# A change to a kernel

A Trainium2 kernel in raw Bass. Each change is traced through the code before it is run; then its result is given, and at the end why.

## The inputs

From the reference program:

~~~python
kernel_name = 'mk_gps_d2_gnn_r8_7fe35a'
~~~

The reference program's inputs, by name, type and shape:

~~~text
x: float32 [6250, 256]
src: int32 [100000]
dst: int32 [100000]
L0_gnn_w11: float32 [256, 256]
L0_gnn_b11: float32 [256]
L0_gnn_w12: float32 [256, 256]
L0_gnn_b12: float32 [256]
L0_gnn_w21: float32 [256, 256]
L0_gnn_b21: float32 [256]
L0_gnn_w22: float32 [256, 256]
L0_gnn_b22: float32 [256]
L0_mix_wq: float32 [256, 256]
L0_mix_wk: float32 [256, 256]
L0_mix_wv: float32 [256, 256]
L0_mix_wo: float32 [256, 256]
L0_mix_bo: float32 [256]
L0_mix_ln_k_g: float32 [64]
L0_mix_ln_k_b: float32 [64]
L0_mix_ln_v_g: float32 [64]
L0_mix_ln_v_b: float32 [64]
L0_ffn_weight: float32 [256, 256]
L0_ffn_bias: float32 [256]
L1_gnn_W: float32 [256, 64]
L1_gnn_Wl: float32 [4, 64]
L1_gnn_Wr: float32 [4, 64]
L1_gnn_b: float32 [64]
L1_mix_w_norm1: float32 [256]
L1_mix_w_qkv: float32 [256, 768]
L1_mix_w_out: float32 [256, 256]
L1_mix_b_out: float32 [256]
L1_mix_w_norm2: float32 [256]
L1_ffn_gamma: float32 [256]
L1_ffn_beta: float32 [256]
L1_ffn_Wr: float32 [256, 8]
L1_ffn_br: float32 [8]
L1_ffn_W1: float32 [8, 256, 512]
L1_ffn_b1: float32 [8, 512]
L1_ffn_W2: float32 [8, 512, 256]
L1_ffn_b2: float32 [8, 256]
~~~

## The kernel

This version passes the check below. Parts that the changes do not touch are left out, as marked.

~~~python
from contextlib import ExitStack
import concourse.bass as bass
from concourse import mybir
P = 128
N, D = 6250, 256
E = 100000
EDGE_ROOM = (E + 2 * P - 1) // P * P
TILES = (N + P - 1) // P
TAIL = N - (TILES - 1) * P
NPAD = TILES * P
LANES = 125
COLS = E // LANES
CH = 10
# ... lines 14 to 26 left out
SC = (SLOT_TILES + P - 1) // P
AW = 260
GW = 68
EXPERTS, HID = 8, 512
EX_TILES = ((2 * N + EXPERTS * (P - 1)) // P + 1) // 2 * 2
RING = 8
# ... lines 33 to 48 left out
    def sb(self, name, shape, dt=F32):
        return self.ctx.enter_context(self.nc.sbuf_tensor(f"{self.name}_{name}", shape, dt))
    def ps(self, name, shape=(P, 512), dt=F32):
        return self.ctx.enter_context(self.nc.psum_tensor(f"{self.name}_{name}", list(shape), dt))
    def sem(self, name):
        self.taken.append(self.nc.alloc_semaphore(f"{self.name}_{name}"))
        return self.taken[-1]
# ... lines 56 to 110 left out
def row_to_all(ap, parts=P):
    return ap.partition_broadcast(parts)
def stage_load(nc, m):
    with Stage(nc, "load") as st:
# ... lines 115 to 130 left out
        def _(sp):
# ... lines 132 to 160 left out
            sp.dma_start(m.X[0:TAIL, (TILES - 1) * D:TILES * D], m.x[whole:N, :]).then_inc(x_in, 16)
# ... lines 162 to 170 left out
        def _(pool):
            nc.gpsimd.memset(m.next_i[:, :], NOWHERE).then_inc(next_set, 1)
            nc.gpsimd.memset(m.X[:, (TILES - 1) * D:TILES * D], 0.0).then_inc(x_clear, 1)
# ... lines 174 to 240 left out
def stage_stats(nc, m, name, eps, with_rms=False):
    with Stage(nc, name) as st:
        parts = st.sb("parts", [P, TILES, 6])
        a, b = st.sb("a", [P, TILES]), st.sb("b", [P, TILES])
        var_done, root_done = st.sem("var_done"), st.sem("root_done")
        block = st.block()
        @block.vector
        def _(v):
# ... lines 249 to 265 left out
            v.drain().then_inc(var_done, 1)
            v.wait_ge(root_done, 1)
            nc.vector.reciprocal(m.rstd[:, :], m.rms_out[:, :])
            if with_rms:
# ... lines 270 to 275 left out
                v.drain().then_inc(var_done, 1)
                v.wait_ge(root_done, 2)
                nc.vector.reciprocal(b[:, :], m.rms_out[:, :])
                v.drain()
                nc.vector.tensor_tensor(m.rms_in[:, :], b[:, :], m.rstd[:, :], ALU.mult)
        @block.scalar
        def _(act):
            act.wait_ge(var_done, 1)
            nc.scalar.activation(m.rms_out[:, :], a[:, :], ACT.Sqrt).then_inc(root_done, 1)
            if with_rms:
                act.wait_ge(var_done, 2)
                nc.scalar.activation(m.rms_out[:, :], a[:, :], ACT.Sqrt).then_inc(root_done, 1)
class KeyValueSums:
    W2 = P + 1
    WIDE = 2 * (P + 1) + 2
    def __init__(self, nc, m, st):
        self.nc, self.m = nc, m
        self.xt, self.kn, self.vn = st.sb("kv_xt", [P, D]), st.sb("kv_kn", [P, D]), st.sb("kv_vn", [P, 2, P + 1])
        self.sq, self.mu = st.sb("kv_sq", [P, 2 * D]), st.sb("kv_mu", [P, 16])
        self.s2, self.va, self.rt = (st.sb(f"kv_{n}", [P, 8]) for n in ("s2", "va", "rt"))
# ... lines 296 to 301 left out
    def dve_begin(self, v):
# ... lines 303 to 309 left out
        nc.vector.tensor_tensor(w, w, self.mu[:, :].unsqueeze(2).broadcast_to([P, 16, 64]), ALU.subtract)
        v.drain().then_inc(self.centred, 1)
    def sp_load(self, sp, i):
        if i >= 1:
            sp.wait_ge(self.projected, i)
        sp.dma_start(self.xt[:, :], self.m.xnT[i * P:(i + 1) * P, :]).then_inc(self.xt_in, 16)
# ... lines 316 to 319 left out
    def pe_project(self, pe, i):
# ... lines 321 to 323 left out
        for c in range(2):
            mm = self.nc.tensor.matmul(self.pkv[:, :], self.xt[:, c * P:c * P + P], self.m.wkvT[:, c, :], start=(c == 0),
# ... lines 326 to 332 left out
    def dve_variance(self, v, i):
# ... lines 334 to 339 left out
        nc.vector.tensor_scalar(self.va[:, :], self.s2[:, :], 1.0 / 64, 1e-5, ALU.mult, ALU.add).then_inc(self.root_in, 1)
    def act_root(self, act, i):
# ... lines 342 to 344 left out
        self.nc.scalar.activation(self.rt[:, :], self.va[:, :], ACT.Sqrt).then_inc(self.rooted, 1)
    def dve_norm(self, v, i):
# ... lines 347 to 350 left out
        nc.vector.reciprocal(self.s2[:, :], self.rt[:, :])
# ... lines 352 to 354 left out
        for c in range(2):
            last = nc.vector.tensor_tensor(self.groups(self.vn[:, c, 0:P]), self.groups(self.pkv[:, D + c * P:D + c * P + P]),
                                           r[:, 4 + 2 * c:6 + 2 * c, :], ALU.mult)
        last.then_inc(self.kn_made, 1)
# ... lines 359 to 374 left out
class MixMatrix:
# ... lines 376 to 394 left out
    def pe_rows(self, pe):
        pe.wait_ge(self.spread_made, 1)
        for c in range(2):
            mm = self.nc.tensor.matmul(self.pv[:, c * P:c * P + P], self.spread[:, c * P:c * P + P], self.m.ident[:, :], start=True, stop=True)
# ... lines 399 to 423 left out
    def act_keep(self, act):
        act.wait_ge(self.u_done, 1)
        for c in range(2):
            self.nc.scalar.copy(self.u[c][:, :], self.pu[:, c * D:c * D + D])
# ... lines 428 to 435 left out
    def act_matrix(self, act):
        act.wait_ge(self.m_done, 1)
        for k in range(2):
            self.nc.scalar.copy(self.m.mixM[:, k, :], self.pu[:, k * D:k * D + D])
# ... lines 440 to 448 left out
def bins_of_histogram(nc, v, t, hist, base):
# ... lines 450 to 458 left out
    nc.vector.tensor_tensor(start[:, :], ends[:, :], tot[:, :], ALU.subtract)
# ... lines 460 to 462 left out
    for j in range(CH):
# ... lines 464 to 484 left out
class OrderedBins:
# ... lines 486 to 494 left out
    def pe_order(self, pe):
        nc, m = self.nc, self.m
        pe.wait_ge(self.keyed_made, 1)
        for k, t in enumerate((self.keyed, self.tiles)):
            tr = nc.tensor.transpose(self.ps[0:TILES, k * P:k * P + P], t[:, :], m.ident[:, :])
# ... lines 500 to 509 left out
    def dve_tables(self, v, t, off_i, bin_f, bin_i, bin_out):
# ... lines 511 to 525 left out
        nc.vector.tensor_tensor(self.first[:, :], self.ps[:, TILES:2 * TILES], self.tiles[:, :], ALU.subtract)
# ... lines 527 to 539 left out
        nc.vector.tensor_tensor(self.inside[:, :, :], self.inside[:, :, :], cmp[:, :, :], ALU.subtract)
# ... lines 541 to 545 left out
        nc.vector.tensor_copy(bin_i[:, :], bin_f[:, :]).then_inc(bin_out, 1)
# ... lines 547 to 554 left out
def slot_tables(nc, m, v, t, off_i, end, bin_f, bin_i, bin_out, left, step):
# ... lines 556 to 558 left out
    if step == 0:
# ... lines 560 to 564 left out
        nc.vector.tensor_tensor(below[:, :], a[:, :], below[:, :], ALU.subtract)
# ... lines 566 to 568 left out
    elif step == 1:
# ... lines 570 to 576 left out
        nc.vector.tensor_copy(bin_i[:, :], off[:, :]).then_inc(bin_out, 1)
# ... lines 578 to 590 left out
def one_hot_of_chunk(nc, m, to, c, key):
    bins = m.iota_row[0:LANES, 0:TILES].unsqueeze(1).broadcast_to([LANES, CH, TILES])
    k = cols(key, c * CH, CH).unsqueeze(2).broadcast_to([LANES, CH, TILES])
    return nc.vector.tensor_tensor(to[:, :, :], k, bins, ALU.is_equal)
class Ranking:
    def __init__(self, nc, m, st, key, base, run):
        self.nc, self.m, self.key, self.base, self.run = nc, m, key, base, run
        self.oh = [st.sb(f"rank_oh{s}", [LANES, CH, TILES], BF16) for s in range(2)]
        self.at = st.sb("at", [LANES, CH, TILES])
        self.oh_made, self.before, self.counted, self.after = (
            st.sem(s) for s in ("oh_made", "before", "counted", "after"))
# ... lines 602 to 628 left out
    def dve_rank(self, v, c, s):
# ... lines 630 to 632 left out
        self.nc.vector.tensor_reduce(cols(self.key, c * CH, CH), self.at[:, :, :], X_AXIS, ALU.add)
        v.drain()
class Scatter:
# ... lines 636 to 639 left out
    def columns(self, pool, first, count):
# ... lines 641 to 649 left out
                pool.indirect_dma_start(self.m.edges[self.which].rearrange("(e a) -> e a", a=1),
                                        bass.IndirectOffsetOnAxis(ap=self.idx[:, s, k:k + 1], axis=0),
                                        self.pay[:, s, k:k + 1], None).then_inc(self.sent[s], 16)
        in_twos(pool, count // 8, batch)
        for s in range(2):
# ... lines 655 to 661 stand in the diff
        bin_i = st.sb("bin_i", [P, SC], I32)
        oh = [st.sb(f"oh{k}", [LANES, CH, TILES], BF16) for k in range(RING3)]
        tables = (*(st.sb(n, [P, TILES]) for n in ("tot", "a", "b", "start", "below")), st.sb("ti", [P, TILES], I32),
                  st.sb("off", [P, SC]), st.sb("cmp", [P, SC, TILES]))
        raw, part = (st.sb(n, [P, SC, P], I32) for n in ("raw", "part"))
        loc, nbr = (st.sb(n, [P, SC, P]) for n in ("loc", "nbr"))
        key_i = part[:, :, :].rearrange("p c n -> p (c n)")[0:LANES, 0:COLS]
        down = nbr[:, :, :].rearrange("p c n -> p (c n)")[0:LANES, 0:COLS - 1]
# ... lines 670 to 676 stand in the diff
        ranking, scatter = Ranking(nc, m, st, key, base, tr[0]), Scatter(nc, m, st, 0, rank_i)
        ordered = OrderedBins(nc, m, st)
        (hot_made, hot_used, hist_done, wrong_made, wrong_sum, known, ranked, off_made, slots_ready, slots_turned, var_done,
         root_done, xn_made, xn_turned, rx_made, xt_made) = (st.sem(n) for n in (
             "hot_made", "hot_used", "hist_done", "wrong_made", "wrong_sum", "known", "ranked", "off_made", "slots_ready",
             "slots_turned", "var_done", "root_done", "xn_made", "xn_turned", "rx_made", "xt_made"))
        as_is, bin_out, bin_stored, bin_in, sorted_in = (st.sem(n) for n in ("as_is", "bin_out", "bin_stored", "bin_in", "sorted_in"))
        out_rx, out_xt = st.sems("out_rx"), st.sems("out_xt")
# ... lines 685 to 688 left out
        def _(v):
            nc.vector.tensor_scalar(key_i, m.packed[:, :], BITS + 7, None, ALU.logical_shift_right)
            v.drain()
            nc.vector.tensor_copy(m.key[:, :], key_i)
            v.drain()
            nc.vector.tensor_scalar(key_i, m.packed[:, :], NOWHERE, 7, ALU.bitwise_and, ALU.logical_shift_right)
# ... lines 695 to 700 stand in the diff
                one_hot_of_chunk(nc, m, oh[c % RING3], c, key).then_inc(hot_made, 1)
            nc.vector.tensor_scalar(m.next_i[:, :], m.next_i[:, :], 7, None, ALU.logical_shift_right)
            nc.vector.tensor_tensor(down, key[:, 0:COLS - 1], key[:, 1:COLS], ALU.is_gt)
            v.drain()
            nc.vector.tensor_copy(wrong[:, 0:1], m.next_i[:, :])
            nc.vector.tensor_reduce(wrong[:, 1:2], down, X_AXIS, ALU.add)
            v.drain()
            nc.vector.tensor_tensor(wrong[:, 2:3], key[:, COLS - 1:COLS], wrong[:, 0:1], ALU.is_gt)
# ... lines 709 to 713 left out
            ordered.dve_tables(v, tables, off_i, bin_f, bin_i, bin_out)
            nc.vector.tensor_scalar(va[0:1, 0:1], hist[0:1, CT:CT + 1], 1.0, None, ALU.min)
            v.drain()
            nc.vector.tensor_copy(m.unsorted[:, :], va[0:1, 0:1])
            v.drain().then_inc(known, 1)
            v.wait_ge(known, 1)
            with v.If(v.value_load(m.unsorted[0:1, 0:1], min_val=0, max_val=1) != 0):
                ranking.dve_one_hot(v, t_v, 0, 0)
                def chunk(c, s):
                    ranking.dve_read(v, t_v, c)
                    ranking.dve_rank(v, c, s)
                    if not (isinstance(c, int) and c == CHUNKS - 1):
# ... lines 726 to 728 left out
                with v.Fori(1, CHUNKS // 2 - 1) as q:
                    chunk(q * 2, 0)
                    chunk(q * 2 + 1, 1)
                chunk(CHUNKS - 2, 0)
                chunk(CHUNKS - 1, 1)
# ... lines 734 to 754 stand in the diff
            v.drain()
            nc.vector.tensor_copy(loc[:, :, :], part[:, :, :])
            v.drain()
            nc.vector.tensor_scalar(part[:, :, :], raw[:, :, :], BITS, None, ALU.logical_shift_right)
            for c in range(SC):
                nc.vector.tensor_scalar(loc[:, c, :], loc[:, c, :], bin_f2[:, c:c + 1], None, ALU.add)
# ... lines 761 to 778 stand in the diff
                nc.vector.tensor_copy(t[:, 512:SC * P], tr[2 * k + 1][:, 0:SC * P - 512])
        @block.gpsimd
        def _(pool):
            pool.wait_ge(as_is, 16)
            pool.wait_ge(known, 1)
            with pool.If(pool.value_load(m.unsorted[0:1, 0:1], min_val=0, max_val=1) != 0):
                pool.wait_ge(ranked, 1)
                scatter.columns(pool, 0, COLS)
            pool.wait_ge(off_made, 1)
            for k in range(SC):
                pool.indirect_dma_start(raw[:, k, :], None, m.edges[0].rearrange("(r c) -> r c", c=P),
                                        bass.IndirectOffsetOnAxis(ap=off_i[:, k:k + 1], axis=1)).then_inc(sorted_in, 16)
        @block.tensor
        def _(pe):
# ... lines 793 to 806 stand in the diff
                ranking.pe_begin(pe, t_t)
                def chunk(c, s):
                    ranking.pe_rest(pe, t_t, c, s)
                    if not (isinstance(c, int) and c == CHUNKS - 1):
                        ranking.pe_lanes_above(pe, t_t, c + 1, 1 - s)
                chunk(0, 0)
                chunk(1, 1)
                with pe.Fori(1, CHUNKS // 2 - 1) as q:
                    chunk(q * 2, 0)
                    chunk(q * 2 + 1, 1)
                chunk(CHUNKS - 2, 0)
# ... lines 818 to 861 stand in the diff
            sp.wait_ge(bin_in, 16)
def stage_slots(nc, m):
    with Stage(nc, "slots") as st:
        raw = st.sb("raw", [P, SC, P], I32)
        part = st.sb("part", [P, SC, P], I32)
        loc, nbr, past = st.sb("loc", [P, SC, P]), st.sb("nbr", [P, SC, P]), st.sb("past", [P, SC, P])
        pt = [st.ps(f"pt{k}") for k in range(4)]
        sorted_in, slots_ready, turned, bin_in = (st.sem(s) for s in ("sorted_in", "slots_ready", "turned", "bin_in"))
# ... lines 870 to 877 left out
        def _(sp):
            sp.dma_start(m.bin_row[:, :], m.bin_dram[1].rearrange("(a c) -> a c", a=1)).then_inc(bin_in, 16)
            sp.wait_ge(bin_in, 16)
        @block.vector
        def _(v):
# ... lines 883 to 895 left out
            for k, t in enumerate((m.LOC, m.GI)):
                nc.vector.tensor_copy(t[:, 0:512], pt[2 * k][:, :])
                nc.vector.tensor_copy(t[:, 512:SC * P], pt[2 * k + 1][:, 0:SC * P - 512])
        @block.tensor
        def _(pe):
            pe.wait_ge(slots_ready, 1)
            for k, t in enumerate((loc, nbr)):
                for c in range(SC):
                    nc.tensor.transpose(pt[2 * k + c // 4][:, (c % 4) * P:(c % 4 + 1) * P], t[:, c, :], m.ident[:, :])
            pe.drain().then_inc(turned, 1)
class GroupRanks:
    def __init__(self, nc, m, st, bank):
        self.nc, self.m = nc, m
        self.ge, self.rows = st.sb("ge", [LANES, GC, TILES], BF16), st.sb("rows", [LANES, TILES + 1])
        self.scratch = st.sb("picked", [LANES, COLS])
# ... lines 911 to 944 left out
    def dve_pick(self, v, g):
# ... lines 946 to 948 left out
        nc.vector.tensor_tensor(self.step[:, 1:TILES], q[:, 1:TILES], q[:, 0:TILES - 1], ALU.subtract)
# ... lines 950 to 1058 left out
class RunTables:
    def __init__(self, nc, m, st, sums, turns):
# ... lines 1061 to 1076 left out
        self.bin_f, self.bin_i = st.sb("bin_f", [P, SC]), st.sb("bin_i", [P, SC], I32)
        self.sums, self.turns = sums, turns
        (self.q_in, self.cleared, self.here_made, self.summed, self.at_made, self.turned, self.bin_out,
         self.bin_stored) = (st.sem(n) for n in ("q_in", "cleared", "here_made", "here_summed", "at_made", "turned_at",
# ... lines 1081 to 1085 left out
    def sp_end(self, sp):
        sp.wait_ge(self.bin_out, 1)
        sp.dma_start(self.m.bin_dram[1].rearrange("(c p) -> p c", p=P), self.bin_i[:, :],
                     allow_slow_non_contiguous=True).then_inc(self.bin_stored, 16)
        sp.wait_ge(self.bin_stored, 16)
# ... lines 1091 to 1096 left out
    def pe_turn(self, pe):
        pe.wait_ge(self.at_made, 1)
        for k in range(2):
            tr = self.nc.tensor.transpose(self.turns[0:RUNS, k * GROUPS:(k + 1) * GROUPS], self.at[k],
                                          self.m.ident[0:GROUPS, 0:GROUPS])
# ... lines 1102 to 1104 left out
    def dve_step(self, v, i):
# ... lines 1106 to 1109 left out
        if i == 0:
            v.wait_ge(self.q_in, 16)
            nc.vector.tensor_tensor(self.here[:, :], self.upto[:, 0:TILES], self.upto[:, 1:TILES + 1],
                                    ALU.subtract).then_inc(self.here_made, 1)
# ... lines 1114 to 1132 left out
        elif i == 3:
            prefix(nc, v, a, b)
            nc.vector.tensor_tensor(start[:, :], a[:, :], below[:, :], ALU.subtract)
        elif i == 4:
            nc.vector.tensor_tensor(self.to[:, :], self.to[:, :], start[0:GROUPS, :], ALU.add)
            nc.vector.tensor_tensor(self.by[:, :], self.ends[:, :], self.runs[:, :], ALU.subtract)
# ... lines 1139 to 1142 left out
        elif i in (5, 6, 7, 8):
            slot_tables(nc, m, v, self.tables, m.off_i, SRC_END, self.bin_f, self.bin_i, self.bin_out, m.left, i - 5)
        elif 9 <= i < 17:
# ... lines 1146 to 1148 left out
            for k, t in enumerate((self.frm, self.to)):
                nc.vector.tensor_tensor(self.by[:, 0:TILES - 1], t[:, 1:TILES], t[:, 0:TILES - 1], ALU.subtract)
# ... lines 1151 to 1189 left out
class Rounds:
# ... lines 1191 to 1210 left out
    def act_one_hots(self, act, r):
# ... lines 1212 to 1214 left out
        for k in range(RING):
            t = r * RING + k
            nc.scalar.activation(self.S[:, h, k, :], m.iota_row[:, :], ACT.Square, bias=m.LOC[:, t:t + 1], scale=-1.0)
        act.drain()
        half = self.S[:, h, :, :].rearrange("p k n -> p (k n)")
        nc.scalar.activation(half, half, ACT.Relu, bias=m.ones[:, 0:1], scale=-1.0).then_inc(self.s_made, 1)
# ... lines 1221 to 1225 left out
    def pe_sums(self, pe, r, first, last):
        for k in range(first, last):
# ... lines 1228 to 1231 left out
    def dve_starts(self, v, r):
        return [v.snap(b * AW) for b in bins_of_round(self.nc, self.m, DVE, r)]
    def dve_add(self, v, r, k, start):
        v.drain()
        v.wait_ge(self.summed, r * RING + k + 1)
        acc = cols(self.m.ACC, start, D)
        self.nc.vector.tensor_tensor(acc, acc, self.ps[k % self.NB][:, 0:D], ALU.add).then_inc(self.added, 1)
class NodeNet:
# ... lines 1240 to 1246 left out
    def act_take(self, act, u):
# ... lines 1248 to 1251 left out
        self.nc.scalar.copy(self.hs[:, :], cols(self.m.ACC, at, D)).then_inc(self.taken, 1)
# ... lines 1253 to 1259 left out
    def act_turned(self, act, u):
# ... lines 1261 to 1263 left out
        self.nc.scalar.copy(self.ht[:, :], self.ps[:, 0:D]).then_inc(self.ht_made, 1)
# ... lines 1265 to 1410 left out
def stage_conv2(nc, m):
    with Stage(nc, "conv2") as st:
# ... lines 1413 to 1415 left out
        xt, t, a = (m.packed_room[:, k * D:(k + 1) * D].bitcast(F32) for k in range(3))
        xn, xnt = st.sb("xn", [P, D]), st.sb("xnt", [P, D])
        nb22, both = m.b12r, st.sb("both", [P, D])
        six, mv, root, rstd, eps = st.sb("six", [P, 6]), st.sb("mv", [P, 2]), st.sb("root", [P, 1]), st.sb("rstd", [P, 1]), st.sb("eps", [P, 1])
        sort, tables = GroupSort(nc, m, st, sort_bank), RunTables(nc, m, st, out_bank, sort_bank)
        mix = MixMatrix(nc, m, st, net.hs, net.ht, net.h1, (xn, xnt), (ffn_bank, net_bank))
        weights_in, xt_in, var_made, rooted, xn_made, xn_turned, xnt_made, ffn_ps, ffn_read = (
            st.sem(n) for n in ("weights_in", "xt_in", "var_made", "rooted", "xn_made", "xn_turned", "xnt_made", "ffn_ps", "ffn_read"))
# ... lines 1424 to 1431 left out
        def _(sp):
# ... lines 1433 to 1439 left out
            for r in range(LAST + 1):
                if here(g := turn_of(r, 2, GROUPS)):
                    sort.sp_store(sp, g)
                if here(u := turn_of(r, START + 1)):
# ... lines 1444 to 1446 left out
                    sp.dma_start(xt[:, :], m.xnT[bass.ds(at, P), :]).then_inc(xt_in, 16)
# ... lines 1448 to 1450 left out
        def _(act):
            rounds.act_one_hots(act, 0)
            for r in range(LAST + 1):
# ... lines 1454 to 1463 left out
                if here(u := turn_of(r, START + 4)):
                    act.wait_ge(var_made, u + 1)
                    if u >= 1:
                        act.wait_ge(xn_made, u)
                    nc.scalar.activation(root[:, :], mv[:, 1:2], ACT.Sqrt, bias=eps[:, 0:1]).then_inc(rooted, 1)
                if here(u := turn_of(r, START + 5)):
                    act.wait_ge(xn_turned, u + 1)
                    if u >= 1:
                        act.wait_ge(ffn_ps, u)
                    nc.scalar.copy(xnt[:, :], ffn_bank[:, 0:D]).then_inc(xnt_made, 1)
# ... lines 1474 to 1476 left out
        def _(pe):
            def turn_xn(u):
                pe.wait_ge(xn_made, u + 1)
# ... lines 1480 to 1483 left out
                tr.then_inc(xn_turned, 1)
# ... lines 1485 to 1529 left out
        def _(v):
# ... lines 1531 to 1546 left out
            def norm(u):
# ... lines 1548 to 1550 left out
                if u >= 1:
                    v.wait_ge(xn_turned, u)
                v.drain()
                nc.vector.tensor_scalar(xn[:, :], x, mv[:, 0:1], rstd[:, :], ALU.subtract, ALU.mult).then_inc(xn_made, 1)
# ... lines 1555 to 1606 left out
def stage_rms(nc, m):
    with Stage(nc, "rms") as st:
        a, b = st.sb("a", [P, TILES]), st.sb("b", [P, TILES])
        mw1p = st.sb("mw1p", [P, 2])
        var_done, root_done, late = st.sem("var_done"), st.sem("root_done"), st.sem("late")
        block = st.block()
        @block.sync
        def _(sp):
            chunks = lambda w: w.rearrange("(c p) n -> p c n", p=P)
            sp.dma_start(mw1p[:, :], m.mw1.rearrange("(c p) -> p c", p=P), allow_slow_non_contiguous=True).then_inc(late, 16)
# ... lines 1617 to 1619 left out
        def _(v):
# ... lines 1621 to 1632 left out
            v.drain().then_inc(var_done, 1)
            v.wait_ge(root_done, 1)
# ... lines 1635 to 1641 left out
            v.drain().then_inc(var_done, 1)
            v.wait_ge(root_done, 2)
# ... lines 1644 to 1650 left out
        def _(act):
            act.wait_ge(var_done, 1)
            nc.scalar.activation(m.rms_out[:, :], a[:, :], ACT.Sqrt).then_inc(root_done, 1)
            act.wait_ge(var_done, 2)
            nc.scalar.activation(m.rms_out[:, :], a[:, :], ACT.Sqrt).then_inc(root_done, 1)
def stage_attn_kv(nc, m, runs):
    W2 = P + 1
    with Stage(nc, "akv") as st:
        two = lambda n, w: [st.sb(f"{n}{s}", [P, w]) for s in range(2)]
        xr, xt, g, low, ex, kp = two("xr", D), two("xt", D), two("g", 72), two("low", D), two("ex", D), two("kp", D)
        vp = [st.sb(f"vp{s}", [P, 2, W2]) for s in range(2)]
        kv_sum = st.sb("kv_sum", [P, 2 * W2])
        pt, pk, pg = ([st.ps(f"{n}{s}") for s in range(2)] for n in ("pt", "pk", "pg"))
        psum_kv = st.ps("kv")
        xr_made, turned, xt_made, projected, low_made, ex_made, kp_made, vp_made, g_made, used, vones, sums = (
            st.sem(n) for n in ("xr_made", "turned", "xt_made", "projected", "low_made", "ex_made", "kp_made", "vp_made",
                                "g_made", "used", "vones", "sums"))
        out_xt, out_g = st.sems("out_xt"), st.sems("out_g")
# ... lines 1669 to 1671 left out
        def _(v):
# ... lines 1673 to 1675 left out
            def norm(i, s):
# ... lines 1677 to 1679 left out
                nc.vector.tensor_scalar(xr[s][:, :], cols(m.X, i * D, D), cols(m.mean, i, 1), cols(m.rms_in, i, 1),
                                        ALU.subtract, ALU.mult).then_inc(xr_made, 1)
# ... lines 1682 to 1707 left out
        def _(act):
            act.wait_ge(vones, 1)
            def turned_out(i, s):
                act.wait_ge(turned, i + 1)
                if reused(i):
                    act.wait_ge(projected, i - 1)
                    act.wait_ge(out_xt[s], dma_count_before(i, s))
                held(act, ta)
                nc.scalar.copy(xt[s][:, :], pt[s][:, 0:D]).then_inc(xt_made, 1)
            def tile(i, s, rows):
# ... lines 1718 to 1726 left out
                nc.scalar.activation(g[s][:, :], pg[s][:, 0:72], ACT.Copy, scale=cols(m.rms_out, i, 1)).then_inc(g_made, 1)
                nc.scalar.activation(cols(m.EL, i * 4, 4), pg[s][:, 68:72], ACT.Copy, scale=cols(m.rms_out, i, 1))
                nc.scalar.copy(vp[s][:, :, 0:P], pg[s][:, D:2 * D].rearrange("p (c n) -> p c n", c=2)).then_inc(vp_made, 1)
# ... lines 1730 to 1736 left out
        def _(pe):
            nc.tensor.matmul(psum_kv[:, 0:2 * W2], m.ones[:, :], m.zeros[:, 0:2 * W2], start=True, stop=False, skip_group_check=True)
            def turn(i, s):
                pe.wait_ge(xr_made, i + 1)
                if reused(i):
                    pe.wait_ge(xt_made, i - 1)
                held(pe, tt)
                for c in range(2):
                    tr = nc.tensor.transpose(pt[s][:, c * P:c * P + P], xr[s][:, c * P:c * P + P], m.ident[:, :])
                tr.then_inc(turned, 1)
# ... lines 1747 to 1754 left out
            def tile(i, s, rows):
# ... lines 1756 to 1759 left out
                pe.wait_ge(xt_made, i + 1)
# ... lines 1761 to 1782 left out
        def _(sp):
            def tile(i, s, rows):
                sp.wait_ge(xt_made, i + 1)
                held(sp, ts)
                sp.dma_start(m.xrT[bass.ds(i * P, P), :], xt[s][:, :]).then_inc(out_xt[s], 16)
# ... lines 1788 to 1791 left out
            for s in range(2):
                sp.wait_ge(out_xt[s], dma_count(TILES - 1 - s, s))
                sp.wait_ge(out_g[s], dma_count(TILES - 1 - s, s))
class QueriesBeside:
    W = P + 4
    def __init__(self, nc, m, st, bank, out_bank):
# ... lines 1798 to 1800 left out
        self.xt, self.low, self.ex, self.qp, self.o, self.ot, self.h, self.t = (
            st.sb(n, [P, D]) for n in ("xt", "low", "ex", "qp", "o", "ot", "h", "t"))
        self.xb = [st.sb(f"xb{s}", [P, D]) for s in range(2)]
        self.den, self.z, self.shift = st.sb("den", [P, 2, 4]), st.sb("z", [P, 2, 4]), st.sb("shift", [P, TILES])
        self.six, self.mv, self.ms, self.rt, self.eps = (st.sb(n, [P, w]) for n, w in (("six", 6), ("mv", 2), ("ms", 1), ("rt", 1), ("eps", 1)))
        self.q, self.po = bank, out_bank
        (self.weights_in, self.scaled, self.xt_in, self.q_ps, self.ex_made, self.qp_made, self.n_ps, self.o_made, self.t_ps,
         self.ot_made, self.po_ps, self.xn_made, self.h_made, self.ms_made, self.rooted) = (
            st.sem(n) for n in ("weights_in", "scaled", "xt_in", "q_ps", "ex_made", "qp_made", "n_ps", "o_made", "t_ps",
                                "ot_made", "po_ps", "xn_made", "h_made", "ms_made", "rooted"))
    def sp_all(self, sp):
        m = self.m
        chunks = lambda w: w.rearrange("(c p) n -> p c n", p=P)
        sp.dma_start(self.mw1p[:, :], m.mw1.rearrange("(c p) -> p c", p=P), allow_slow_non_contiguous=True).then_inc(self.weights_in, 16)
# ... lines 1815 to 1818 left out
        for i in range(TILES):
            if i >= 1:
                sp.wait_ge(self.q_ps, i)
            sp.dma_start(self.xt[:, :], m.xrT[i * P:(i + 1) * P, :]).then_inc(self.xt_in, 16)
        sp.wait_ge(self.xt_in, TILES * 16)
    def dve_begin(self, v):
# ... lines 1825 to 1830 left out
        v.drain().then_inc(self.scaled, 1)
    def pe_queries(self, pe, i):
        pe.wait_ge(self.xt_in, i * 16 + 16)
        if i == 0:
            pe.wait_ge(self.scaled, 1)
# ... lines 1836 to 1842 left out
    def act_exponents(self, act, i):
# ... lines 1844 to 1848 left out
        self.nc.scalar.activation(self.ex[:, :], self.low[:, :], ACT.Exp, scale=-1.0).then_inc(self.ex_made, 1)
# ... lines 1850 to 1883 left out
    def act_turned(self, act, i):
# ... lines 1885 to 1887 left out
        self.nc.scalar.copy(self.ot[:, :], self.po[:, 0:D]).then_inc(self.ot_made, 1)
# ... lines 1889 to 1893 left out
    def act_norm(self, act, i):
        m = self.m
        if i == 0:
            act.wait_ge(self.scaled, 1)
        if i >= 2:
            act.wait_ge(self.h_made, i - 1)
        self.nc.scalar.activation(self.xb[i % 2][:, :], m.X[:, i * D:(i + 1) * D], ACT.Identity, scale=m.rstd[:, i:i + 1],
                                  bias=self.shift[:, i:i + 1]).then_inc(self.xn_made, 1)
    def dve_biased(self, v, i):
        v.wait_ge(self.xn_made, i + 1)
# ... lines 1904 to 1920 left out
    def act_root(self, act, i):
        act.wait_ge(self.ms_made, i + 1)
        self.nc.scalar.activation(self.rt[:, :], self.ms[:, :], ACT.Sqrt, bias=self.eps[:, 0:1]).then_inc(self.rooted, 1)
# ... lines 1924 to 1932 left out
def stage_gat(nc, m):
    with Stage(nc, "gat") as st:
# ... lines 1935 to 1971 left out
        def _(act):
            for r in range(-DEEP, ROUNDS):
                if here(i := turn_of(r, 6)):
                    asked.act_root(act, i)
                if there(r + 3):
# ... lines 1977 to 1979 left out
                    nc.scalar.copy(flat(ST, (r + 3) % 2), pst[:, :]).then_inc(st_made, 1)
# ... lines 1981 to 1984 left out
                if there(r + 1):
# ... lines 1986 to 1988 left out
                    nc.scalar.copy(flat(S, (r + 1) % 2), flat(SB, (r + 1) % DEEP)).then_inc(s_made, 1)
                if here(i := turn_of(r, 1)):
                    asked.act_norm(act, i)
                if there(r + 4):
# ... lines 1993 to 2000 left out
                    nc.scalar.activation(flat(SB, h), flat(SB, h), ACT.Relu, bias=m.ones[:, 0:1], scale=-1.0).then_inc(sb_made, 1)
                if there(r + 2):
# ... lines 2003 to 2006 left out
                    nc.scalar.activation(M[:, g * RING:(g + 1) * RING, D:AW], lk[:, r % 2, :, :], ACT.Exp).then_inc(e_made, 1)
# ... lines 2008 to 2052 left out
        def _(v):
# ... lines 2054 to 2066 left out
            def add(r, k):
# ... lines 2068 to 2072 left out
                nc.vector.tensor_tensor(acc, acc, ps[k % NB][:, 0:AW], ALU.add).then_inc(added, 1)
            for r in range(-DEEP, ROUNDS):
# ... lines 2075 to 2112 left out
                for q in range(4):
                    if there(r + 1):
                        last = nc.vector.tensor_tensor(Mg[:, :, 64 * q:64 * q + 64], msg[:, g1 * RING:(g1 + 1) * RING, 0:64],
                                                       Mg[:, :, D + q:D + q + 1].broadcast_to([P, RING, 64]), ALU.mult)
                        if q == 3:
                            last.then_inc(m_made, 1)
# ... lines 2119 to 2124 left out
def stage_heads_to_router(nc, m):
    with Stage(nc, "heads") as st:
        GROUP, OS, ES, TS = 7, 8, 4, 4
        rs = st.sb("rs", [P, TILES, 4])
        o, low, ex = st.sb("o", [P, OS, D]), st.sb("low", [P, ES, D]), st.sb("ex", [P, ES, D])
        parts = st.sb("parts", [P, TILES, 6])
        a, b, q, root, shift = (st.sb(n, [P, TILES]) for n in ("a", "b", "q", "root", "shift"))
        t, u, xm, xt = (st.sb(n, [P, TS, D]) for n in ("t", "u", "xm", "xt"))
# ... lines 2133 to 2135 left out
        pt = [st.ps(f"pt{k}") for k in range(2)]
        pl = st.ps("pl")
        o_made, low_made, ex_made, o_read, x_made, var_made, root_made, scaled, t_made, u_made, xm_made = (
            st.sem(n) for n in ("o_made", "low_made", "ex_made", "o_read", "x_made", "var_made", "root_made", "scaled",
                                "t_made", "u_made", "xm_made"))
        turned, xt_made, l_made, zeroed, zero_out = (st.sem(n) for n in ("turned", "xt_made", "l_made", "zeroed", "zero_out"))
# ... lines 2142 to 2146 left out
        def _(v):
# ... lines 2148 to 2166 left out
            def scale_and_shift(g):
# ... lines 2168 to 2171 left out
                nc.vector.scalar_tensor_tensor(out=shift[:, n], in0=m.mean[:, n], scalar=-1.0, in1=m.rstd[:, n],
                                               op0=ALU.mult, op1=ALU.mult).then_inc(scaled, 1)
# ... lines 2174 to 2202 left out
        def _(act):
            for j in range(TILES + 19):
                if there(j - 2):
                    i = j - 2
                    act.wait_ge(o_made, i + 1)
                    nc.scalar.activation(low[:, i % ES, :], o[:, i % OS, :], ACT.Relu, scale=-1.0).then_inc(low_made, 1)
                if there(j - 3):
# ... lines 2210 to 2213 left out
                    nc.scalar.activation(ex[:, i % ES, :], low[:, i % ES, :], ACT.Exp, scale=-1.0).then_inc(ex_made, 1)
# ... lines 2215 to 2219 left out
                if there(j - 16):
                    i = j - 16
                    act.wait_ge(scaled, i // GROUP + 1)
# ... lines 2223 to 2225 left out
                    nc.scalar.activation(t[:, i % TS, :], x_of(i), ACT.Identity, scale=m.rstd[:, i:i + 1],
                                         bias=shift[:, i:i + 1]).then_inc(t_made, 1)
                if there(j - 18):
# ... lines 2229 to 2232 left out
                    nc.scalar.copy(xt[:, i % TS, :], pt[i % 2][:, 0:D]).then_inc(xt_made, 1)
# ... lines 2234 to 2249 left out
        def _(pe):
            for j in range(TILES + 1):
                if there(j):
                    pe.wait_ge(xm_made, j + 1)
                    if j >= 2:
                        pe.wait_ge(xt_made, j - 1)
# ... lines 2256 to 2258 left out
                if there(j - 1):
                    i = j - 1
                    pe.wait_ge(xt_made, i + 1)
# ... lines 2262 to 2431 left out
def stage_experts(nc, m):
    with Stage(nc, "experts") as st:
        two = lambda n, w: [st.sb(f"{n}{s}", [P, w]) for s in range(2)]
        xe, xt, hb, hg, ht, y = two("xe", D), two("xt", D), two("hb", HID), two("hg", HID), two("ht", HID), two("y", D)
        pt, ph, pg, po = ([st.ps(f"{n}{s}") for s in range(2)] for n in ("pt", "ph", "pg", "po"))
        x_in, turned, xt_made, h_ps, hb_made, hg_made, h_turned, ht_made, y_ps, y_made, stored = (
            st.sems("x_in"), *(st.sem(n) for n in ("turned", "xt_made", "h_ps", "hb_made", "hg_made", "h_turned",
# ... lines 2439 to 2467 left out
        def _(pe):
# ... lines 2469 to 2485 left out
            def tile(t, s):
                e_last, e = experts_of(PE, t)
                pe.wait_ge(x_in[s], dma_count(t, s))
                if reused(t):
                    pe.wait_ge(xt_made, t - 1)
# ... lines 2491 to 2496 left out
                pe.wait_ge(xt_made, t + 1)
# ... lines 2498 to 2510 left out
        def _(act):
            def turned_h(t, s):
# ... lines 2513 to 2516 left out
                nc.scalar.copy(ht[s][:, :], pg[s][:, :]).then_inc(ht_made, 1)
            def tile(t, s):
# ... lines 2519 to 2522 left out
                nc.scalar.copy(xt[s][:, :], pt[s][:, 0:D]).then_inc(xt_made, 1)
# ... lines 2524 to 2605 left out
    def sb(name, shape, dt=F32):
        return dense.enter_context(nc.sbuf_tensor(name, shape, dt))
# ... lines 2608 to 2626 left out
    m.parts = sb("parts", [P, TILES * 6])
# ... lines 2628 to 2634 left out
        def sb(name, shape, dt=F32):
            return graph.enter_context(nc.sbuf_tensor(name, shape, dt))
# ... lines 2637 to 2640 left out
        m.bin_row = sb("bin_row", [1, SC * P], I32)
        m.ACC = sb("ACC", [P, TILES * AW])
# ... lines 2643 to 2650 left out
        def sb(name, shape, dt=F32):
            return experts.enter_context(nc.sbuf_tensor(name, shape, dt))
# ... lines 2653 to 2663 left out
def gps_program(nc, args, out):
    with ExitStack() as ctx:
# ... lines 2666 to 2669 left out
        def sb(name, shape, dt=F32):
            return ctx.enter_context(nc.sbuf_tensor(name, shape, dt))
        def dram(name, shape, dt=F32):
            return nc.dram_tensor(name, shape, dt).ap()
        m.relu_xn_table = dram("relu_xn_table", [NPAD, D])
        m.conv1_table = dram("conv1_table", [NPAD, D])
        m.attn_table = dram("attn_table", [NPAD, GW])
        m.xnT = dram("xnT", [NPAD, D])
# ... lines 2678 to 2684 left out
        m.bin_dram = [nc.dram_tensor(f"bins_by_{e}", [SC * P], I32).ap() for e in ("dst", "src")]
        m.X = sb("X", [P, TILES * D])
        m.ident = sb("ident", [P, P])
# ... lines 2688 to 2701 left out
        m.mean, m.rstd, m.rms_in, m.rms_out = (
            sb(n, [P, TILES]) for n in ("mean", "rstd", "rms_in", "rms_out"))
# ... lines 2704 to 2724 left out
~~~

## The check

Each version is built for the chip and then run in the instruction-level simulator with its race detector on. The run must end, and the outputs must be finite and agree with the reference within bounds. A version can fail by a data race, a semaphore race, a deadlock, NaN or inf, wrong values, a read of memory that it has not written, or a refusal by the build. The simulator fills memory that was never written with NaN and refuses most reads of bytes that still belong to an earlier tile.

## Change 1, to the kernel above

~~~diff
--- before.py
+++ after.py
@@ -655,7 +655,7 @@
             pool.wait_ge(self.sent[s], count * 8)
 def stage_begin(nc, m):
     with Stage(nc, "begin") as st:
-        CHUNKS, RING3, KEEP = COLS // CH, 3, 4
+        CHUNKS, RING3, KEEP, LATER = COLS // CH, 3, 6, 34
         key = st.sb("key", [LANES, COLS])
         base = st.sb("base", [P, CH, TILES])
         off_i, bin_f = st.sb("off_i", [P, SC], I32), st.sb("bin_f", [P, SC])
@@ -670,7 +670,8 @@
         rank_i = st.sb("rank_i", [LANES, COLS], I32)
         wrong, bin_f2 = st.sb("wrong", [LANES, 4]), st.sb("bin_f2", [P, SC])
         parts = st.sb("parts", [P, TILES, 6])
-        va, vb = st.sb("va", [P, TILES]), st.sb("vb", [P, TILES])
+        va, vb, shift = (st.sb(n, [P, TILES]) for n in ("va", "vb", "shift"))
+        scaled = st.sem("scaled")
         xn, rx, xt = (st.sb(n, [P, w, D]) for n, w in (("xn", KEEP), ("rx", 2), ("xt", 2)))
         hist, tr = st.ps("hist"), [st.ps(f"tr{k}") for k in range(4)]
         pt = [st.ps(f"pt{k}") for k in range(2)]
@@ -695,6 +696,26 @@
             v.drain()
             nc.vector.tensor_copy(key[:, :], key_i)
             v.drain()
+            for i in range(TILES):
+                nc.vector.bn_stats(parts[:, i, :], m.X[:, i * D:(i + 1) * D])
+            v.drain()
+            f = lambda k: parts[:, :, k]
+            nc.vector.tensor_tensor(va[:, :], f(1), f(4), ALU.add)
+            nc.vector.tensor_tensor(vb[:, :], f(1), f(4), ALU.subtract)
+            nc.vector.tensor_tensor(m.rms_out[:, :], f(2), f(5), ALU.add)
+            v.drain()
+            nc.vector.tensor_scalar(m.mean[:, :], va[:, :], 0.5, None, ALU.mult)
+            nc.vector.scalar_tensor_tensor(out=vb[:, :], in0=vb[:, :], scalar=0.25, in1=vb[:, :], op0=ALU.mult, op1=ALU.mult)
+            v.drain()
+            nc.vector.scalar_tensor_tensor(out=vb[:, :], in0=m.rms_out[:, :], scalar=1.0 / D, in1=vb[:, :], op0=ALU.mult, op1=ALU.add)
+            v.drain()
+            nc.vector.tensor_scalar(va[:, :], vb[:, :], 1e-5, None, ALU.add)
+            v.drain().then_inc(var_done, 1)
+            v.wait_ge(root_done, 1)
+            nc.vector.reciprocal(m.rstd[:, :], m.rms_out[:, :])
+            v.drain()
+            nc.vector.scalar_tensor_tensor(out=shift[:, :], in0=m.mean[:, :], scalar=-1.0, in1=m.rstd[:, :], op0=ALU.mult,
+                                           op1=ALU.mult).then_inc(scaled, 1)
             for c in range(CHUNKS):
                 if c >= RING3:
                     v.wait_ge(hot_used, c - RING3 + 1)
@@ -734,21 +755,6 @@
                 nc.vector.tensor_copy(rank_i[:, :], key[:, :]).then_inc(ranked, 1)
             nc.vector.tensor_scalar(bin_f2[:, :], bin_f[:, :], -float(P), None, ALU.mult)
             v.drain().then_inc(off_made, 1)
-            for i in range(TILES):
-                nc.vector.bn_stats(parts[:, i, :], m.X[:, i * D:(i + 1) * D])
-            v.drain()
-            f = lambda k: parts[:, :, k]
-            nc.vector.tensor_tensor(va[:, :], f(1), f(4), ALU.add)
-            nc.vector.tensor_tensor(vb[:, :], f(1), f(4), ALU.subtract)
-            nc.vector.tensor_tensor(m.rms_out[:, :], f(2), f(5), ALU.add)
-            v.drain()
-            nc.vector.tensor_scalar(m.mean[:, :], va[:, :], 0.5, None, ALU.mult)
-            nc.vector.scalar_tensor_tensor(out=vb[:, :], in0=vb[:, :], scalar=0.25, in1=vb[:, :], op0=ALU.mult, op1=ALU.mult)
-            v.drain()
-            nc.vector.scalar_tensor_tensor(out=vb[:, :], in0=m.rms_out[:, :], scalar=1.0 / D, in1=vb[:, :], op0=ALU.mult, op1=ALU.add)
-            v.drain()
-            nc.vector.tensor_scalar(va[:, :], vb[:, :], 1e-5, None, ALU.add)
-            v.drain().then_inc(var_done, 1)
             ordered.dve_units(v)
             v.wait_ge(sorted_in, 16 * SC)
             nc.vector.tensor_scalar(part[:, :, :], raw[:, :, :], NOWHERE, None, ALU.bitwise_and)
@@ -761,18 +767,6 @@
             v.drain()
             nc.vector.tensor_copy(nbr[:, :, :], part[:, :, :])
             v.drain().then_inc(slots_ready, 1)
-            v.wait_ge(root_done, 1)
-            nc.vector.reciprocal(m.rstd[:, :], m.rms_out[:, :])
-            v.drain()
-            for i in range(TILES):
-                x, k = m.X[:, i * D:(i + 1) * D], i % KEEP
-                if i >= KEEP:
-                    v.wait_ge(xn_turned, i - KEEP + 1)
-                    v.wait_ge(rx_made, i - KEEP + 1)
-                nc.vector.tensor_scalar(xn[:, k, :], x, m.mean[:, i:i + 1], m.rstd[:, i:i + 1],
-                                        ALU.subtract, ALU.mult).then_inc(xn_made, 1)
-                nc.vector.tensor_scalar(m.ACC[:, i * AW:i * AW + D], x, m.mean[:, i:i + 1], m.rstd[:, i:i + 1],
-                                        ALU.subtract, ALU.mult)
             v.wait_ge(slots_turned, 1)
             for k, t in enumerate((m.LOC, m.GI)):
                 nc.vector.tensor_copy(t[:, 0:512], tr[2 * k][:, :])
@@ -793,14 +787,25 @@
             def edge_of_sum(start):
                 return nc.tensor.matmul(hist[:, 0:CT], m.ones_bf[0:LANES, :], m.zeros_bf[0:LANES, 0:CT], start=start,
                                         stop=not start, skip_group_check=True)
+            def turn(i):
+                pe.wait_ge(xn_made, i + 1)
+                if i >= 2:
+                    pe.wait_ge(xt_made, i - 1)
+                for c in range(2):
+                    last = nc.tensor.transpose(pt[i % 2][:, c * P:c * P + P], xn[:, i % KEEP, c * P:c * P + P], m.ident[:, :])
+                last.then_inc(xn_turned, 1)
             edge_of_sum(True)
             for c in range(CHUNKS):
                 pe.wait_ge(hot_made, c + 1)
                 nc.tensor.matmul(hist[:, 0:CT], m.ones_bf[0:LANES, :], flat(oh[c % RING3]), start=False, stop=False,
                                  skip_group_check=True).then_inc(hot_used, 1)
+                if c % 3 == 2 and c // 3 < CHUNKS // 3:
+                    turn(c // 3)
             edge_of_sum(False).then_inc(hist_done, 1)
             pe.wait_ge(wrong_made, 1)
             nc.tensor.matmul(hist[:, CT:CT + 1], m.ones[0:LANES, :], wrong[:, 3:4], start=True, stop=True).then_inc(wrong_sum, 1)
+            for i in range(CHUNKS // 3, LATER):
+                turn(i)
             ordered.pe_order(pe)
             pe.wait_ge(known, 1)
             with pe.If(pe.value_load(m.unsorted[0:1, 0:1], min_val=0, max_val=1) != 0):
@@ -818,44 +823,53 @@
                 chunk(CHUNKS - 1, 1)
                 ranking.pe_end()
             ordered.pe_place(pe)
+            for i in range(LATER, TILES):
+                turn(i)
             pe.wait_ge(slots_ready, 1)
             for k, t in enumerate((loc, nbr)):
                 for c in range(SC):
                     last = nc.tensor.transpose(tr[2 * k + c // 4][:, (c % 4) * P:(c % 4 + 1) * P], t[:, c, :], m.ident[:, :])
             last.then_inc(slots_turned, 1)
-            for i in range(TILES):
-                pe.wait_ge(xn_made, i + 1)
-                if i >= 2:
-                    pe.wait_ge(xt_made, i - 1)
-                for c in range(2):
-                    last = nc.tensor.transpose(pt[i % 2][:, c * P:c * P + P], xn[:, i % KEEP, c * P:c * P + P], m.ident[:, :])
-                last.then_inc(xn_turned, 1)
         @block.scalar
         def _(act):
             act.wait_ge(var_done, 1)
             nc.scalar.activation(m.rms_out[:, :], va[:, :], ACT.Sqrt).then_inc(root_done, 1)
-            for i in range(TILES):
-                act.wait_ge(xn_made, i + 1)
+            act.wait_ge(scaled, 1)
+            for i in range(TILES + 2):
+                if i < TILES:
+                    x, k = m.X[:, i * D:(i + 1) * D], i % KEEP
+                    if i >= KEEP:
+                        act.wait_ge(xn_turned, i - KEEP + 1)
+                    nc.scalar.activation(xn[:, k, :], x, ACT.Identity, scale=m.rstd[:, i:i + 1],
+                                         bias=shift[:, i:i + 1]).then_inc(xn_made, 1)
+                    if i >= 2:
+                        act.wait_ge(out_rx[i % 2], i // 2 * 16)
+                    nc.scalar.activation(rx[:, i % 2, :], x, ACT.Relu, scale=m.rstd[:, i:i + 1],
+                                         bias=shift[:, i:i + 1]).then_inc(rx_made, 1)
+                    nc.scalar.activation(m.ACC[:, i * AW:i * AW + D], x, ACT.Identity, scale=m.rstd[:, i:i + 1],
+                                         bias=shift[:, i:i + 1])
                 if i >= 2:
-                    act.wait_ge(out_rx[i % 2], i // 2 * 16)
-                nc.scalar.activation(rx[:, i % 2, :], xn[:, i % KEEP, :], ACT.Relu).then_inc(rx_made, 1)
-                act.wait_ge(xn_turned, i + 1)
-                if i >= 2:
-                    act.wait_ge(out_xt[i % 2], i // 2 * 16)
-                nc.scalar.copy(xt[:, i % 2, :], pt[i % 2][:, 0:D]).then_inc(xt_made, 1)
+                    j = i - 2
+                    act.wait_ge(xn_turned, j + 1)
+                    if j >= 2:
+                        act.wait_ge(out_xt[j % 2], j // 2 * 16)
+                    nc.scalar.copy(xt[:, j % 2, :], pt[j % 2][:, 0:D]).then_inc(xt_made, 1)
         @block.sync
         def _(sp):
             sp.dma_start(m.edges[0][0:E].rearrange("(p c) -> p c", p=LANES), m.packed[:, :]).then_inc(as_is, 16)
             sp.wait_ge(as_is, 16)
-            sp.wait_ge(bin_out, 1)
-            sp.dma_start(m.bin_dram[0].rearrange("(c p) -> p c", p=P), bin_i[:, :], allow_slow_non_contiguous=True).then_inc(bin_stored, 16)
-            sp.wait_ge(bin_stored, 16)
-            sp.dma_start(m.bin_row[:, :], m.bin_dram[0].rearrange("(a c) -> a c", a=1)).then_inc(bin_in, 16)
-            for i in range(TILES):
-                sp.wait_ge(rx_made, i + 1)
-                sp.dma_start(m.relu_xn_table[i * P:(i + 1) * P, :], rx[:, i % 2, :]).then_inc(out_rx[i % 2], 16)
-                sp.wait_ge(xt_made, i + 1)
-                sp.dma_start(m.xnT[i * P:(i + 1) * P, :], xt[:, i % 2, :]).then_inc(out_xt[i % 2], 16)
+            for i in range(TILES + 2):
+                if i < TILES:
+                    sp.wait_ge(rx_made, i + 1)
+                    sp.dma_start(m.relu_xn_table[i * P:(i + 1) * P, :], rx[:, i % 2, :]).then_inc(out_rx[i % 2], 16)
+                if i >= 2:
+                    sp.wait_ge(xt_made, i - 1)
+                    sp.dma_start(m.xnT[(i - 2) * P:(i - 1) * P, :], xt[:, i % 2, :]).then_inc(out_xt[i % 2], 16)
+                if i == 40:
+                    sp.wait_ge(bin_out, 1)
+                    sp.dma_start(m.bin_dram[0].rearrange("(c p) -> p c", p=P), bin_i[:, :], allow_slow_non_contiguous=True).then_inc(bin_stored, 16)
+                    sp.wait_ge(bin_stored, 16)
+                    sp.dma_start(m.bin_row[:, :], m.bin_dram[0].rearrange("(a c) -> a c", a=1)).then_inc(bin_in, 16)
             for k in range(2):
                 sp.wait_ge(out_rx[k], 16 * ((TILES + 1 - k) // 2))
                 sp.wait_ge(out_xt[k], 16 * ((TILES + 1 - k) // 2))
~~~

### Trace

1. The hunks in order.
   - Constants: `KEEP` goes 4 to 6 and `LATER` = 34 is new.
   - Allocation: `shift` [P, TILES] and semaphore `scaled` are new. `xn` grows from [P,4,D] to [P,6,D].
   - DVE: the statistics, reciprocal and new `shift` move ahead of the one-hot loop. The old statistics block and the old normalise loop (writes of `xn` and `m.ACC`) are removed.
   - PE: `turn(i)` is new. It runs at every third chunk, then for 26..33, then for 34..48. The old final loop is removed.
   - ACT: writes `xn`, `rx` and `m.ACC`, and copies `pt` to `xt` two tiles later.
   - SP: stores of `rx` and `xt` are skewed by two, and the bin transfers move to i == 40.

2. Numbers. TILES = 49, TAIL = 6250 - 6144 = 106, COLS = 800, CHUNKS = 80, CHUNKS // 3 = 26. In the chunk loop, c = 2, 5, ..., 77 gives turns 0..25, and c = 79 has 79 % 3 = 1. `range(26, 34)` and `range(34, 49)` follow. Each of the 49 tiles is turned once, in order.

3. DVE statistics. `bn_stats` fills `parts`, then a drain. `va`, `vb` and `m.rms_out` are written, then a drain. Each later read of `vb`, `va` or `m.rms_out` has a drain in front. `v.drain().then_inc(var_done, 1)` releases the Sqrt, and `v.wait_ge(root_done, 1)` holds the reciprocal. After it come `v.drain()` and `shift = -mean * rstd`, which increments `scaled`. ACT's `act.wait_ge(scaled, 1)` therefore covers `shift`, and the drain before it covers `m.rstd` and `m.mean`. All three are written before ACT's first read.

4. Does the later scratch use of `va[0:1, 0:1]` (the unsorted flag) damage the variance? Formerly it ran before the statistics, now after. The Sqrt that reads `va` finished before `root_done` reached 1, and DVE waited for that. Nothing printed reads `va` as variance afterwards. `shift` is a separate tensor that nobody overwrites.

5. Could `m.X` be unready at the earlier read? Its load and its tail memset belong to `stage_load` with that stage's own semaphores, and the removed code carried no wait on them either. The stage exit is left out. No printed line inside begin supplied an X wait that the move passes over.

6. `xn` ring. ACT at i >= 6 waits `xn_turned >= i - 5`. Slot i % 6 was last read by turn i - 6, whose increment makes the count i - 5. At i = 6 the value is 1, and at i = 48 it is 43. The removed `rx_made` wait guarded ACT's read of `xn` for Relu. Relu now reads `m.X`, so that reader no longer exists.

7. `rx` ring. At i = 2, `out_rx[0] >= 16` means store 0 landed. At i = 48, `out_rx[0] >= 384` means 24 stores (0..46). Store i waits `rx_made >= i + 1`, and that write waited for store i - 2, so two increments of one semaphore are never in flight together.

8. `pt` banks. `turn(i)` for i >= 2 waits `xt_made >= i - 1`, so the copy of tile i - 2 out of the same bank is complete. The ACT copy of j waits `xn_turned >= j + 1`, and the next PE write to that bank, turn j + 2, waits for this copy. PE and ACT never meet in one bank. The `hist` accumulation is in its own bank, so transposes between its matmuls clear no bits there. `ordered` and `ranking` receive no `pt`.

9. `xt` ring. In iteration i, ACT handles j = i - 2 and waits `out_xt[j % 2] >= j // 2 * 16`. SP in iteration i waits `xt_made >= i - 1 = j + 1`, reads `xt[:, i % 2]`, the same parity as j, and writes rows j*P..(j+1)*P. The last trip i = 50 stores tile 48. The final waits are 16*25 for k = 0 and 16*24 for k = 1, matching 25 even and 24 odd tiles.

10. Is there a cycle early on? PE at c = 2 waits `xn_made` 1. ACT gives it after `scaled`, which DVE reaches without any PE product. DVE then makes one-hots and waits on `hot_used`, which PE supplies. ACT iteration 2 copies tile 0 once turn 0 is done; turn 2 needs `xt_made` 1, from that iteration. At a middle trip, turn 10 needs `xn_made` 11 and `xt_made` 9. ACT iteration 10 produces both, and its copy of tile 8 needs only turn 8. SP waits only for `as_is` and these counts.

11. Turns 26..33 precede `pe_order`. Turn 33 needs `xn_made` 34 and `xt_made` 32, from ACT iteration 33. That iteration needs `xn_turned` 28 for the slot, `out_rx[1]` 256 (store 31), `xn_turned` 32 (turn 31) and `out_xt[1]` 240 (store 29). SP supplies the stores by its iteration 31, ahead of the i == 40 block.

12. Does SP's `bin_out` wait at i == 40 close a loop? SP first needs `rx_made` 41 and `xt_made` 39, so turn 38, which lies after `pe_place`. `bin_out` is incremented in `dve_tables`, before `known`. PE passes `known` before `pe_place`, so `dve_tables` cannot depend on `pe_place`. Could `pe_place` or `dve_units` want `bin_in`? `OrderedBins(nc, m, st)` is built before `bin_in` and is not handed it; the only printed wait on it here is SP's last line. When SP reaches i == 40, `bin_out` is already 1.

13. In the pause at `known`, ACT stops at iteration 36 on `xn_turned` 35, since 34 tiles are turned. DVE waits directly for nothing from ACT after `scaled`, and Pool needs only `as_is`, `known`, `ranked` and `off_made`. PE resumes with turn 34 after `pe_place`, whether or not the branch runs. `slots_ready` then comes from DVE through `sorted_in`, independent of turns 34..48. Their bodies are partly left out, but no ACT or SP role for `ranking` is printed.

14. `m.ACC` is now written by ACT, columns i*AW to i*AW + D, as DVE did. Nothing printed in begin reads or writes it otherwise. It carries no increment, as with DVE's former writes; publication rests on the unseen stage exit. Copies with increments follow it on ACT, whose queue the Trainium skill calls strict FIFO.

15. Values and operands. Identity with scale rstd and bias -mean*rstd equals the old normalisation up to rounding, and Relu of it equals the old `rx`. The [P,1] fp32 scale and bias operands are legal, and `act_norm` uses the same form. Padded zero rows stay finite, since variance carries 1e-5.

16. Space. Growth is 2048 bytes for `xn` and 196 for `shift` per partition, against 224 KiB. `m.X` (50176) and `m.ACC` (50960) are about 99 KiB, but the other tensors are partly unseen, so no total can be formed. One more semaphore is small.

17. Weighing. No fault was found. The riskiest new access is the transpose into `pt` amid the histogram, closed by `pe.wait_ge(xt_made, i - 1)`. The riskiest wait is `bin_out` at i == 40, closed by its increment coming before `known`. Residual doubt lies in unseen stage bodies and total space. The forecast is a pass.

Verdict before the run: it passes the check (chance of passing: 85 in 100).

### Result

The version passed the check. It also gave the right result on a Trainium2 chip.

## Why change 1 passed

A near version deadlocked:

~~~text
DeadlockException: Deadlock detected!
simulate(): machine quiescent with 37 timeline(s) still parked — deadlock:
  core 0 I-1381: parked on SemWait { wait: SyncWait { sync_type: semaphore, id: 136, ant_name: Some("begin_out_rx0"), wait_mode: sem_ge_imm, wait_value: Some(16), wait_reg: None }, receive_overhead_ns: 8 }
  core 0 I-1760: parked on SemWait { wait: SyncWait { sync_type: semaphore, id: 132, ant_name: Some("begin_bin_out"), wait_mode: sem_ge_imm, wait_value: Some(1), wait_reg: None }, receive_overhead_ns: 0 }
[cut]
~~~

From that version to this one:

~~~diff
--- before.py
+++ after.py
@@ -859,13 +859,16 @@
             sp.dma_start(m.edges[0][0:E].rearrange("(p c) -> p c", p=LANES), m.packed[:, :]).then_inc(as_is, 16)
             sp.wait_ge(as_is, 16)
-            sp.wait_ge(bin_out, 1)
-            sp.dma_start(m.bin_dram[0].rearrange("(c p) -> p c", p=P), bin_i[:, :], allow_slow_non_contiguous=True).then_inc(bin_stored, 16)
-            sp.wait_ge(bin_stored, 16)
-            sp.dma_start(m.bin_row[:, :], m.bin_dram[0].rearrange("(a c) -> a c", a=1)).then_inc(bin_in, 16)
-            for i in range(TILES):
-                sp.wait_ge(rx_made, i + 1)
-                sp.dma_start(m.relu_xn_table[i * P:(i + 1) * P, :], rx[:, i % 2, :]).then_inc(out_rx[i % 2], 16)
-                sp.wait_ge(xt_made, i + 1)
-                sp.dma_start(m.xnT[i * P:(i + 1) * P, :], xt[:, i % 2, :]).then_inc(out_xt[i % 2], 16)
+            for i in range(TILES + 2):
+                if i < TILES:
+                    sp.wait_ge(rx_made, i + 1)
+                    sp.dma_start(m.relu_xn_table[i * P:(i + 1) * P, :], rx[:, i % 2, :]).then_inc(out_rx[i % 2], 16)
+                if i >= 2:
+                    sp.wait_ge(xt_made, i - 1)
+                    sp.dma_start(m.xnT[(i - 2) * P:(i - 1) * P, :], xt[:, i % 2, :]).then_inc(out_xt[i % 2], 16)
+                if i == 40:
+                    sp.wait_ge(bin_out, 1)
+                    sp.dma_start(m.bin_dram[0].rearrange("(c p) -> p c", p=P), bin_i[:, :], allow_slow_non_contiguous=True).then_inc(bin_stored, 16)
+                    sp.wait_ge(bin_stored, 16)
+                    sp.dma_start(m.bin_row[:, :], m.bin_dram[0].rearrange("(a c) -> a c", a=1)).then_inc(bin_in, 16)
             for k in range(2):
                 sp.wait_ge(out_rx[k], 16 * ((TILES + 1 - k) // 2))
~~~

The easiest place to break is SP's `sp.wait_ge(bin_out, 1)`. In the near version it stands before every store of `rx` and `xt`.

ACT in iteration 2 makes `xn_made` 3, then waits `out_rx[0]` for 16, an increment only SP's first store of `rx` gives. That matches I-1381, parked on `begin_out_rx0` for 16, and I-1760, parked on `begin_bin_out` for 1. The links between them are likely, read from the code. ACT has not copied tile 0, so `turn(2)` after chunk 8 waits for `xt_made` 1. PE has raised `hot_used` to 9, and DVE at c = 12 needs 10. DVE therefore never reaches `ordered.dve_tables`, which raises `bin_out`.

The passing version puts that wait under `if i == 40:`, after the stores of that trip. Before it, SP needs `xt_made` 39, so turn 38 has run. Turn 38 follows PE's `pe.wait_ge(known, 1)`, and DVE raises `known` only after `dve_tables`. `bin_out` is then already 1. The stores of earlier trips keep ACT and PE moving through the histogram and the 34 turns ahead of `pe_order`.

The deciding rule comes from the code: a queue's blocking wait must not precede work that the producer of its semaphore needs before it makes the awaited increment.

The trace in hindsight. The forecast was right. Steps 10 to 12 decided it: the early trips, turn 33's needs, and the proof that `bin_out` is 1 when SP reaches i == 40. Step 12 examined exactly the wait that the near version misplaces, though the trace did not say what an early placement would do.

Recounted: no number is wrong. Step 10 says that ACT's copy of tile 8 needs only turn 8, which is too strong: it also waits for `out_xt[0]` at 64, that is, for SP's store of tile 6. SP makes that store in its trip 8, so the conclusion of the step stands.

Step 5 rested on the left-out stage exit, steps 12 and 13 on bodies of `ordered` and `ranking` not printed, step 14 on the unseen exit, and step 16 on an incomplete space total. The passing result settles the doubts about space and hidden waits for this run. The path where the edges come unsorted is not shown to have run.

To carry over. When work that hands buffers to a storing queue is moved ahead of a computation, check every wait already at the head of that queue: follow its producer back through each engine and see that none needs a store standing behind the wait.
